# A change to a kernel

A Trainium2 kernel in Tile for eight cores. Each change is traced through the code before it is run; then its result is given, and at the end why.

## The inputs

From the reference program:

~~~python
kernel_name = 'mk_macaron_d1_jaxref_r8_867f2d'
_drawn_inputs = setup_float32
def setup_float32(seed: int=0):
    np.random.seed(seed)
    _w = jnp.asarray
    def _L0_attn_setup():
        import jax, jax.numpy as jnp
        import numpy as np
        B, L, D = (2, 256, 128)
        H, HD = (16, 64)
        LD = 32
        key = jax.random.key(0)
        ks = jax.random.split(key, 6)
        s = lambda fan_in: 1.0 / np.sqrt(fan_in)
        x_bld = jax.random.normal(ks[0], (B, L, D), dtype=jnp.float32)
        Wq = jax.random.normal(ks[1], (D, H, HD), dtype=jnp.float32) * s(D)
        Wkv_down = jax.random.normal(ks[2], (D, LD), dtype=jnp.float32) * s(D)
        Wk_up = jax.random.normal(ks[3], (LD, H, HD), dtype=jnp.float32) * s(LD)
        Wv_up = jax.random.normal(ks[4], (LD, H, HD), dtype=jnp.float32) * s(LD)
        Wout = jax.random.normal(ks[5], (H, HD, D), dtype=jnp.float32) * s(H * HD)
        return {'x_bld': x_bld, 'Wq': Wq, 'Wkv_down': Wkv_down, 'Wk_up': Wk_up, 'Wv_up': Wv_up, 'Wout': Wout}
    _L0_attn_in = _L0_attn_setup()
    def _L0_ffn_setup():
        import jax, jax.numpy as jnp
        import numpy as np
        INT4_QMAX = 7.0
        def simulate_quantize_int4(w):
            scale = jnp.max(jnp.abs(w)) / INT4_QMAX
            q = jnp.clip(jnp.round(w / scale), -8.0, 7.0)
            return q * scale
        key = jax.random.key(0)
        k_x, k_w, k_bias, k_a, k_b = jax.random.split(key, 5)
        d_in, features, rank = (128, 128, 16)
        x = jax.random.normal(k_x, (4, 1024, d_in), dtype=jnp.float32)
        kernel = jax.random.normal(k_w, (d_in, features), dtype=jnp.float32)
        bias = jax.random.normal(k_bias, (features,), dtype=jnp.float32)
        a = jax.random.normal(k_a, (d_in, rank), dtype=jnp.float32) * (1.0 / np.sqrt(d_in))
        b = jax.random.normal(k_b, (rank, features), dtype=jnp.float32) * 0.01
        return {'x': x, 'kernel': kernel, 'bias': bias, 'a': a, 'b': b}
    _L0_ffn_in = _L0_ffn_setup()
    _d = {'L0_attn_x_bld': _L0_attn_in['x_bld'], 'L0_attn_Wq': _L0_attn_in['Wq'], 'L0_attn_Wkv_down': _L0_attn_in['Wkv_down'], 'L0_attn_Wk_up': _L0_attn_in['Wk_up'], 'L0_attn_Wv_up': _L0_attn_in['Wv_up'], 'L0_attn_Wout': _L0_attn_in['Wout'], 'L0_ffn_kernel': _L0_ffn_in['kernel'], 'L0_ffn_bias': _L0_ffn_in['bias'], 'L0_ffn_a': _L0_ffn_in['a'], 'L0_ffn_b': _L0_ffn_in['b']}
    _x0 = _d['L0_attn_x_bld']
    _d['L0_attn_x_bld'] = jax.random.normal(jax.random.fold_in(jax.random.key(0), 1), (16, 512, 128), dtype=_x0.dtype)
    del _x0
    return _d
def setup_float32(seed=0):
    import zlib
    import numpy as np
    out = dict(_drawn_inputs(seed))
    spreads = {}
    factors = {'L0_ffn_a': 8.0, 'L0_ffn_b': 8.0}
    for name, (base, spread) in spreads.items():
        noise = np.random.default_rng([zlib.crc32(name.encode()), seed]).standard_normal(out[name].shape)
        drawn = base * np.exp(spread * noise) if base else spread * noise
        out[name] = jnp.asarray(drawn.astype(out[name].dtype))
    for name, factor in factors.items():
        out[name] = (out[name] * factor).astype(out[name].dtype)
    return out
def setup_inputs():
    return {k: jnp.asarray(v).astype(jnp.bfloat16) for k, v in setup_float32(0).items()}
~~~

## The kernel

This version passes the check below.

~~~python
import concourse.bass as bass
from concourse import mybir
BF = mybir.dt.bfloat16
F32 = mybir.dt.float32
ALU = mybir.AluOpType
ACTF = mybir.ActivationFunctionType
AX = mybir.AxisListType
NB, L, D = 2, 512, 128
NT = 8
H, HD, LD = 16, 64, 32
MAGIC = 12582912.0
R7 = 0.14285714924335479736328125
def input_shard_spec():
    return {"L0_attn_x_bld": (("core_a", "core_b", "hbm"), None, None)}
def kernel(tc, ins, outs):
    nc = tc.nc
    out = outs[0]
    x = ins["L0_attn_x_bld"]
    Wq, Wkv = ins["L0_attn_Wq"], ins["L0_attn_Wkv_down"]
    Wk, Wv, Wo = ins["L0_attn_Wk_up"], ins["L0_attn_Wv_up"], ins["L0_attn_Wout"]
    kern, bias, la, lb = ins["L0_ffn_kernel"], ins["L0_ffn_bias"], ins["L0_ffn_a"], ins["L0_ffn_b"]
    V, S, G, PE = nc.vector, nc.scalar, nc.gpsimd, nc.tensor
    with tc.sbuf_pool(name="cst", bufs=1) as cst, \
         tc.sbuf_pool(name="wk", bufs=2) as wk, \
         tc.sbuf_pool(name="pp", bufs=3) as pp, \
         tc.psum_pool(name="ps", bufs=2) as ps, \
         tc.psum_pool(name="py", bufs=2) as py, \
         tc.psum_pool(name="pm", bufs=2) as pm:
        x_sb = cst.tile([128, NT, D], BF, name="x_sb")
        xv = x.rearrange("b (t p) d -> p (b t) d", p=128)
        kern_sb = cst.tile([128, 128], BF, name="kern_sb")
        nc.sync.dma_start(out=kern_sb[:], in_=kern[:, :])
        nc.sync.dma_start(out=x_sb[:, 0:4, :], in_=xv[:, 0:4, :])
        wq_sb = cst.tile([128, 8, 128], BF, name="wq_sb")
        S.dma_start(out=wq_sb[:], in_=Wq.rearrange("d (p two) k -> d p (two k)", two=2))
        wk_sb = cst.tile([32, 8, 128], BF, name="wk_sb")
        S.dma_start(out=wk_sb[:], in_=Wk.rearrange("c (p two) k -> c p (two k)", two=2))
        a_sb = cst.tile([128, 16], BF, name="a_sb")
        nc.sync.dma_start(out=a_sb[:], in_=la[:, :])
        b_sb = cst.tile([16, 128], BF, name="b_sb")
        nc.sync.dma_start(out=b_sb[:], in_=lb[:, :])
        wkv_sb = cst.tile([128, 32], BF, name="wkv_sb")
        nc.sync.dma_start(out=wkv_sb[:], in_=Wkv[:, :])
        bias_bc = cst.tile([128, 128], BF, name="bias_bc")
        nc.sync.dma_start(out=bias_bc[:], in_=bias.rearrange("(o f) -> o f", o=1).to_broadcast((128, 128)))
        nc.sync.dma_start(out=x_sb[:, 4:8, :], in_=xv[:, 4:8, :])
        wv_sb = cst.tile([32, 8, 128], BF, name="wv_sb")
        S.dma_start(out=wv_sb[:], in_=Wv.rearrange("c (p two) k -> c p (two k)", two=2))
        wo_sb = cst.tile([128, 8, 128], BF, name="wo_sb")
        S.dma_start(out=wo_sb[:], in_=Wo.rearrange("(p two) k o -> (two k) p o", two=2))
        mhalf = cst.tile([128, 4], F32, name="mhalf")
        G.memset(mhalf[:], -0.5)
        ones = cst.tile([128, 128], BF, name="ones")
        G.memset(ones[:], 1.0)
        ident = cst.tile([128, 128], BF, name="ident")
        G.affine_select(out=ident[:], in_=ones[:], pattern=[[-1, 128]], base=0, channel_multiplier=1,
                        compare_op=ALU.is_equal, fill=0.0)
        wkT = cst.tile([128, 8, 2, 32], BF, name="wkT")
        G.memset(wkT[:], 0.0)
        wvT = cst.tile([128, 8, 128], BF, name="wvT")
        G.memset(wvT[:], 0.0)
        v1 = cst.tile([128, NT, 33], BF, name="v1")
        G.memset(v1[:], 1.0)
        amax = cst.tile([128, 1], BF, name="amax")
        V.tensor_reduce(out=amax[:], in_=kern_sb[:], axis=AX.X, op=ALU.max, apply_absolute_value=True)
        pa = pm.tile([1, 128], BF, name="pa", tag="m")
        PE.transpose(pa[:], amax[:], ident[:])
        gmax = cst.tile([1, 1], BF, name="gmax")
        V.tensor_reduce(out=gmax[:], in_=pa[:], axis=AX.X, op=ALU.max)
        pg = pm.tile([128, 1], F32, name="pg", tag="m")
        PE.matmul(pg[:], ones[0:1, :], gmax[:], start=True, stop=True)
        gm = cst.tile([128, 1], F32, name="gm")
        V.tensor_copy(gm[:], pg[:])
        s0 = cst.tile([128, 1], F32, name="s0")
        V.tensor_scalar(out=s0[:], in0=gm[:], scalar1=R7, scalar2=None, op0=ALU.mult)
        e0 = cst.tile([128, 1], F32, name="e0")
        V.scalar_tensor_tensor(out=e0[:], in0=s0[:], scalar=-8.0, in1=gm[:], op0=ALU.mult, op1=ALU.add)
        V.tensor_tensor(out=e0[:], in0=e0[:], in1=s0[:], op=ALU.add)
        scale = cst.tile([128, 1], F32, name="scale")
        V.scalar_tensor_tensor(out=scale[:], in0=e0[:], scalar=R7, in1=s0[:], op0=ALU.mult, op1=ALU.add)
        rinv = cst.tile([128, 1], F32, name="rinv")
        V.reciprocal(rinv[:], scale[:])
        shi_b = cst.tile([128, 1], BF, name="shi_b")
        V.tensor_copy(shi_b[:], scale[:])
        nhi = cst.tile([128, 1], F32, name="nhi")
        V.tensor_scalar(out=nhi[:], in0=shi_b[:], scalar1=-1.0, scalar2=None, op0=ALU.mult)
        nlo = cst.tile([128, 1], F32, name="nlo")
        V.tensor_tensor(out=nlo[:], in0=shi_b[:], in1=scale[:], op=ALU.subtract)
        q0 = cst.tile([128, 128], F32, name="q0")
        q1 = cst.tile([128, 128], F32, name="q1")
        rs1 = cst.tile([128, 128], F32, name="rs1")
        V.tensor_scalar(out=q0[:], in0=kern_sb[:], scalar1=rinv[:], scalar2=384.0, op0=ALU.mult, op1=ALU.add)
        V.tensor_scalar(out=q0[:], in0=q0[:], scalar1=-384.0, scalar2=None, op0=ALU.add)
        V.scalar_tensor_tensor(out=rs1[:], in0=q0[:], scalar=nhi[:], in1=kern_sb[:], op0=ALU.mult, op1=ALU.add)
        V.scalar_tensor_tensor(out=rs1[:], in0=q0[:], scalar=nlo[:], in1=rs1[:], op0=ALU.mult, op1=ALU.add)
        V.scalar_tensor_tensor(out=q1[:], in0=rs1[:], scalar=rinv[:], in1=q0[:], op0=ALU.mult, op1=ALU.add)
        V.tensor_scalar(out=q1[:], in0=q1[:], scalar1=MAGIC, scalar2=-MAGIC, op0=ALU.add, op1=ALU.add)
        V.tensor_scalar(out=q1[:], in0=q1[:], scalar1=-8.0, scalar2=7.0, op0=ALU.max, op1=ALU.min)
        hs = cst.tile([128, 1], F32, name="hs")
        V.tensor_scalar(out=hs[:], in0=scale[:], scalar1=0.5, scalar2=None, op0=ALU.mult)
        pat = pm.tile([16, 128], BF, name="pat", tag="m")
        PE.transpose(pat[:], a_sb[:], ident[:])
        aT = cst.tile([16, 128], BF, name="aT")
        S.mul(aT[:], pat[:], 0.5)
        pab = pm.tile([128, 128], F32, name="pab", tag="m")
        PE.matmul(pab[:], aT[:], b_sb[:], start=True, stop=True)
        weff = cst.tile([128, 128], BF, name="weff")
        V.scalar_tensor_tensor(out=weff[:], in0=q1[:], scalar=hs[:], in1=pab[:], op0=ALU.mult, op1=ALU.add)
        hb = cst.tile([128, 128], F32, name="hb")
        G.tensor_scalar(out=hb[:], in0=bias_bc[:], scalar1=0.5, scalar2=None, op0=ALU.mult)
        wqT = cst.tile([128, 8, 128], BF, name="wqT")
        for half in range(2):
            pt = pm.tile([128, 4, 128], BF, name="pt", tag="m")
            for i in range(4):
                PE.transpose(pt[:, i, :], wq_sb[:, half * 4 + i, :], ident[:])
            S.copy(wqT[:, half * 4:half * 4 + 4, :], pt[:])
        pk = pm.tile([128, 8, 32], BF, name="pk", tag="m")
        for i in range(8):
            PE.transpose(pk[:, i, :], wk_sb[:, i, :], ident[0:32, 0:32])
        S.copy(wkT[0:64, :, 0, :], pk[0:64, :, :])
        S.copy(wkT[64:128, :, 1, :], pk[64:128, :, :])
        pw = pm.tile([128, 8, 64], F32, name="pw", tag="m")
        for i in range(8):
            PE.matmul(pw[:, i, :], wqT[:, i, :], wkT[:, i, :, :], start=(i == 0), stop=(i == 7), skip_group_check=True)
        wqk = cst.tile([128, 4, 128], BF, name="wqk")
        S.copy(wqk[:], pw[:].rearrange("p (g i) c -> p g (i c)", g=4))
        wkv4 = cst.tile([128, 4, 32], BF, name="wkv4")
        for r in range(4):
            G.tensor_copy(wkv4[:, r, :], wkv_sb[:])
        wvo = cst.tile([128, 4, 128], BF, name="wvo")
        def prep_wvo():
            pv = pm.tile([128, 8, 32], BF, name="pv", tag="m")
            for i in range(8):
                PE.transpose(pv[:, i, :], wv_sb[:, i, :], ident[0:32, 0:32])
            for par in range(2):
                for hh in range(2):
                    V.tensor_copy(
                        wvT[hh * 64:hh * 64 + 64, par::2, par * 64 + hh * 32:par * 64 + hh * 32 + 32],
                        pv[hh * 64:hh * 64 + 64, par::2, :])
            po = pm.tile([128, 4, 128], F32, name="po", tag="m")
            for i in range(8):
                PE.matmul(po[:, i // 2, :], wvT[:, i, :], wo_sb[:, i, :], start=(i == 0), stop=(i == 7),
                          skip_group_check=True)
            V.tensor_copy(wvo[:], po[:])
        x1 = cst.tile([128, NT, D], F32, name="x1")
        xpb = cst.tile([128, NT, D], F32, name="xpb")
        x1nT = cst.tile([128, NT, 128], BF, name="x1nT")
        latT = cst.tile([128, NT, 128], BF, name="latT")
        qT = cst.tile([128, NB, 4, 512], BF, name="qT")
        r_all = cst.tile([128, NT, 16], F32, name="r_all")
        def layernorm(src, n, dst):
            st = wk.tile([128, 4, 6], F32, name="st")
            mv = wk.tile([128, 4, 2], F32, name="mv")
            rs = wk.tile([128, 4], F32, name="rs")
            for i in range(n):
                V.bn_stats(out=st[:, i, :], in_=src[:, i, :])
                V.bn_aggr(out=mv[:, i, :], in_=st[:, i, :])
            ve = wk.tile([128, 4], F32, name="ve")
            G.tensor_scalar(out=ve[:, 0:n], in0=mv[:, 0:n, 1], scalar1=1e-5, scalar2=None, op0=ALU.add)
            G.tensor_tensor(out=rs[:, 0:n], in0=ve[:, 0:n], in1=mhalf[:, 0:n], op=ALU.pow)
            for i in range(n):
                V.tensor_scalar(out=dst[:, i, :], in0=src[:, i, :], scalar1=mv[:, i, 0:1], scalar2=rs[:, i:i + 1],
                                op0=ALU.subtract, op1=ALU.mult)
        def front(b):
            ts = slice(b * 4, b * 4 + 4)
            cp = S.copy if b == 0 else V.tensor_copy
            G.tensor_tensor(out=xpb[:, ts, :], in0=x_sb[:, ts, :], in1=hb[:].unsqueeze(1).to_broadcast((128, 4, 128)), op=ALU.add)
            xn = wk.tile([128, 4, 128], BF, name="xn")
            layernorm(x_sb[:, ts, :], 4, xn)
            pt = pm.tile([128, 4, 128], BF, name="ptx", tag="m")
            for i in range(4):
                PE.transpose(pt[:, i, :], xn[:, i, :], ident[:])
            xnT = wk.tile([128, 4, 128], BF, name="xnT")
            cp(xnT[:], pt[:])
            pf = pm.tile([128, 4, 128], F32, name="pf", tag="m")
            for i in range(4):
                PE.matmul(pf[:, i, :], xnT[:, i, :], weff[:], start=(i == 0), stop=(i == 3), skip_group_check=True)
            V.tensor_tensor(out=x1[:, ts, :], in0=pf[:], in1=xpb[:, ts, :], op=ALU.add)
            xn2 = wk.tile([128, 4, 128], BF, name="xn2")
            layernorm(x1[:, ts, :], 4, xn2)
            pt2 = pm.tile([128, 4, 128], BF, name="pt2", tag="m")
            for i in range(4):
                PE.transpose(pt2[:, i, :], xn2[:, i, :], ident[:])
            cp(x1nT[:, ts, :], pt2[:])
            xT = x1nT[:, ts, :].rearrange("p t c -> p (t c)")
            pl = pm.tile([128, 512], F32, name="pl", tag="m")
            PE.matmul(pl[:], wkv4[:].rearrange("p a c -> p (a c)"), xT, start=True, stop=True)
            cp(latT[:, ts, :], pl[:].rearrange("p (t c) -> p t c", t=4))
            for g in range(4):
                pq = pm.tile([128, 512], F32, name="pq", tag="m")
                PE.matmul(pq[:], wqk[:, g, :], xT, start=True, stop=True)
                cp(qT[:, b, g, :], pq[:])
            pvv = pm.tile([128, 4, 32], F32, name="pvv", tag="m")
            for i in range(4):
                PE.matmul(pvv[:, i, :], x1nT[:, b * 4 + i, :], wkv_sb[:], start=(i == 0), stop=(i == 3), skip_group_check=True)
            V.tensor_copy(v1[:, ts, 0:32], pvv[:])
        def attn(b, qt):
            t = b * 4 + qt
            yn = wk.tile([128, 4, 4, 32], BF, name="yn")
            for jp in range(2):
                y = py.tile([128, 4, 2, 33], F32, name="y")
                for kb in range(qt + 1):
                    s = ps.tile([128, 2, 4, 128], F32, name="s")
                    for jj in range(2):
                        j = jp * 2 + jj
                        PE.matmul(s[:, jj, :, :], latT[32 * j:32 * j + 32, b * 4 + kb, :],
                                  qT[32 * j:32 * j + 32, b, :, qt * 128:qt * 128 + 128], start=True, stop=True)
                    p = pp.tile([128, 2, 4, 128], BF, name="p")
                    S.activation(p[:], s[:], ACTF.Exp, scale=0.125)
                    if kb == qt:
                        G.affine_select(out=p[:], in_=p[:], pattern=[[0, 8], [1, 128]], base=0, channel_multiplier=-1,
                                        compare_op=ALU.is_ge, fill=0.0)
                    for g in range(4):
                        for jj in range(2):
                            first = kb == 0 and g == 0 and jj == 0
                            last = kb == qt and g == 3 and jj == 1
                            PE.matmul(y[:, g, jj, :], p[:, jj, g, :], v1[:, b * 4 + kb, :], start=first, stop=last,
                                      skip_group_check=True)
                rr = r_all[:, t, jp * 8:jp * 8 + 8].rearrange("p (g j) -> p g j", g=4)
                V.reciprocal(rr, y[:, :, :, 32])
                V.tensor_tensor(out=yn[:, :, jp * 2:jp * 2 + 2, :], in0=y[:, :, :, 0:32],
                                in1=rr.unsqueeze(3).to_broadcast((128, 4, 2, 32)), op=ALU.mult)
            return yn
        def tail(b, qt, yn):
            t = b * 4 + qt
            pt = pm.tile([128, 4, 128], BF, name="pty", tag="m")
            for g in range(4):
                PE.transpose(pt[:, g, :], yn[:, g, :, :].rearrange("p a c -> p (a c)"), ident[:])
            ynT = wk.tile([128, 4, 128], BF, name="ynT")
            V.tensor_copy(ynT[:], pt[:])
            po = pm.tile([128, 128], F32, name="pox", tag="m")
            for g in range(4):
                PE.matmul(po[:], ynT[:, g, :], wvo[:, g, :], start=(g == 0), stop=(g == 3))
            x2 = wk.tile([128, 1, 128], F32, name="x2")
            V.tensor_tensor(out=x2[:, 0, :], in0=po[:], in1=x1[:, t, :], op=ALU.add)
            x2b = wk.tile([128, 128], F32, name="x2b")
            G.tensor_tensor(out=x2b[:], in0=x2[:, 0, :], in1=hb[:], op=ALU.add)
            xn3 = wk.tile([128, 1, 128], BF, name="xn3")
            layernorm(x2, 1, xn3)
            pt3 = pm.tile([128, 128], BF, name="pt3", tag="m")
            PE.transpose(pt3[:], xn3[:, 0, :], ident[:])
            xT3 = wk.tile([128, 128], BF, name="xT3")
            V.tensor_copy(xT3[:], pt3[:])
            pf = pm.tile([128, 128], F32, name="pf3", tag="m")
            PE.matmul(pf[:], xT3[:], weff[:], start=True, stop=True)
            V.tensor_tensor(out=osb[:, t, :], in0=pf[:], in1=x2b[:], op=ALU.add)
        osb = cst.tile([128, NT, D], BF, name="osb")
        recv = cst.tile([128, 8, NT, D], BF, name="recv")
        front(0)
        prep_wvo()
        front(1)
        ov = out.rearrange("(r b) (t p) d -> p r (b t) d", r=8, p=128)
        groups = [list(range(8))]
        with tc.collective(replica_groups=groups, shared_outs=[recv[:]], sems=2) as cc:
            for b in range(2):
                for qt in range(4):
                    tail(b, qt, attn(b, qt))
                inc = cc.remote_dma_broadcast_einops(recv[:, :, b * 4:b * 4 + 4, :], osb[:, b * 4:b * 4 + 4, :],
                                                     remote_sem=cc.sems[b], repeat="R p t c -> S p R t c")
                cc.wait_inc(cc.sems[b], inc, acquire=[recv[:, :, b * 4:b * 4 + 4, :]])
                for r in range(8):
                    nc.sync.dma_start(out=ov[:, r, b * 4:b * 4 + 4, :], in_=recv[:, r, b * 4:b * 4 + 4, :])
~~~

## The check

Each version is built for the chip and then run in the instruction-level simulator with its race detector on. The run must end, and the outputs must be finite and agree with the reference within bounds. A version can fail by a data race, a semaphore race, a deadlock, NaN or inf, wrong values, a read of memory that it has not written, or a refusal by the build. The simulator fills memory that was never written with NaN and refuses most reads of bytes that still belong to an earlier tile. Tile gives a tile its slot at its first write; tiles of one tag take their slots in the order in which the code first writes them, while other ready work may be reordered; a deadlock over slots is found when the kernel is built.

## Change 1, to the kernel above

~~~diff
--- before.py
+++ after.py
@@ -5,9 +5,7 @@
 ALU = mybir.AluOpType
 ACTF = mybir.ActivationFunctionType
 AX = mybir.AxisListType
-NB, L, D = 2, 512, 128
 NT = 8
-H, HD, LD = 16, 64, 32
 MAGIC = 12582912.0
 R7 = 0.14285714924335479736328125
 def input_shard_spec():
@@ -22,114 +20,135 @@
     V, S, G, PE = nc.vector, nc.scalar, nc.gpsimd, nc.tensor
     with tc.sbuf_pool(name="cst", bufs=1) as cst, \
          tc.sbuf_pool(name="wk", bufs=2) as wk, \
-         tc.sbuf_pool(name="pp", bufs=3) as pp, \
+         tc.sbuf_pool(name="pp", bufs=6) as pp, \
          tc.psum_pool(name="ps", bufs=2) as ps, \
          tc.psum_pool(name="py", bufs=2) as py, \
          tc.psum_pool(name="pm", bufs=2) as pm:
-        x_sb = cst.tile([128, NT, D], BF, name="x_sb")
+        def m_tile(shape, dt, name):
+            return pm.tile(shape, dt, name=name, tag="m")
+        x_sb = cst.tile([128, NT, 128], BF, name="x_sb")
         xv = x.rearrange("b (t p) d -> p (b t) d", p=128)
         kern_sb = cst.tile([128, 128], BF, name="kern_sb")
+        wq_sb = cst.tile([128, 8, 128], BF, name="wq_sb")
+        wk_sb = cst.tile([32, 8, 128], BF, name="wk_sb")
+        a_sb = cst.tile([128, 16], BF, name="a_sb")
+        b_sb = cst.tile([16, 128], BF, name="b_sb")
+        wkv_sb = cst.tile([128, 32], BF, name="wkv_sb")
+        bias_bc = cst.tile([128, 128], BF, name="bias_bc")
+        wv_sb = cst.tile([32, 8, 128], BF, name="wv_sb")
+        wo_sb = cst.tile([128, 8, 128], BF, name="wo_sb")
         nc.sync.dma_start(out=kern_sb[:], in_=kern[:, :])
-        nc.sync.dma_start(out=x_sb[:, 0:4, :], in_=xv[:, 0:4, :])
-        wq_sb = cst.tile([128, 8, 128], BF, name="wq_sb")
-        S.dma_start(out=wq_sb[:], in_=Wq.rearrange("d (p two) k -> d p (two k)", two=2))
-        wk_sb = cst.tile([32, 8, 128], BF, name="wk_sb")
+        S.dma_start(out=x_sb[:, 0:4, :], in_=xv[:, 0:4, :])
+        nc.sync.dma_start(out=wq_sb[:], in_=Wq.rearrange("d (p two) k -> d p (two k)", two=2))
         S.dma_start(out=wk_sb[:], in_=Wk.rearrange("c (p two) k -> c p (two k)", two=2))
-        a_sb = cst.tile([128, 16], BF, name="a_sb")
         nc.sync.dma_start(out=a_sb[:], in_=la[:, :])
-        b_sb = cst.tile([16, 128], BF, name="b_sb")
         nc.sync.dma_start(out=b_sb[:], in_=lb[:, :])
-        wkv_sb = cst.tile([128, 32], BF, name="wkv_sb")
         nc.sync.dma_start(out=wkv_sb[:], in_=Wkv[:, :])
-        bias_bc = cst.tile([128, 128], BF, name="bias_bc")
         nc.sync.dma_start(out=bias_bc[:], in_=bias.rearrange("(o f) -> o f", o=1).to_broadcast((128, 128)))
         nc.sync.dma_start(out=x_sb[:, 4:8, :], in_=xv[:, 4:8, :])
-        wv_sb = cst.tile([32, 8, 128], BF, name="wv_sb")
-        S.dma_start(out=wv_sb[:], in_=Wv.rearrange("c (p two) k -> c p (two k)", two=2))
-        wo_sb = cst.tile([128, 8, 128], BF, name="wo_sb")
-        S.dma_start(out=wo_sb[:], in_=Wo.rearrange("(p two) k o -> (two k) p o", two=2))
-        mhalf = cst.tile([128, 4], F32, name="mhalf")
-        G.memset(mhalf[:], -0.5)
+        nc.sync.dma_start(out=wv_sb[:], in_=Wv.rearrange("c (p two) k -> c p (two k)", two=2))
+        nc.sync.dma_start(out=wo_sb[:], in_=Wo.rearrange("(p two) k o -> (two k) p o", two=2))
         ones = cst.tile([128, 128], BF, name="ones")
+        ident = cst.tile([128, 128], BF, name="ident")
         G.memset(ones[:], 1.0)
-        ident = cst.tile([128, 128], BF, name="ident")
         G.affine_select(out=ident[:], in_=ones[:], pattern=[[-1, 128]], base=0, channel_multiplier=1,
                         compare_op=ALU.is_equal, fill=0.0)
         wkT = cst.tile([128, 8, 2, 32], BF, name="wkT")
         G.memset(wkT[:], 0.0)
-        wvT = cst.tile([128, 8, 128], BF, name="wvT")
-        G.memset(wvT[:], 0.0)
+        wkvZ = cst.tile([128, 4, 128], BF, name="wkvZ")
+        G.memset(wkvZ[:], 0.0)
+        eps = cst.tile([128, 1], F32, name="eps")
+        G.memset(eps[:], 1e-5)
         v1 = cst.tile([128, NT, 33], BF, name="v1")
         G.memset(v1[:], 1.0)
-        amax = cst.tile([128, 1], BF, name="amax")
-        V.tensor_reduce(out=amax[:], in_=kern_sb[:], axis=AX.X, op=ALU.max, apply_absolute_value=True)
-        pa = pm.tile([1, 128], BF, name="pa", tag="m")
-        PE.transpose(pa[:], amax[:], ident[:])
-        gmax = cst.tile([1, 1], BF, name="gmax")
-        V.tensor_reduce(out=gmax[:], in_=pa[:], axis=AX.X, op=ALU.max)
-        pg = pm.tile([128, 1], F32, name="pg", tag="m")
-        PE.matmul(pg[:], ones[0:1, :], gmax[:], start=True, stop=True)
-        gm = cst.tile([128, 1], F32, name="gm")
-        V.tensor_copy(gm[:], pg[:])
-        s0 = cst.tile([128, 1], F32, name="s0")
-        V.tensor_scalar(out=s0[:], in0=gm[:], scalar1=R7, scalar2=None, op0=ALU.mult)
-        e0 = cst.tile([128, 1], F32, name="e0")
-        V.scalar_tensor_tensor(out=e0[:], in0=s0[:], scalar=-8.0, in1=gm[:], op0=ALU.mult, op1=ALU.add)
-        V.tensor_tensor(out=e0[:], in0=e0[:], in1=s0[:], op=ALU.add)
-        scale = cst.tile([128, 1], F32, name="scale")
-        V.scalar_tensor_tensor(out=scale[:], in0=e0[:], scalar=R7, in1=s0[:], op0=ALU.mult, op1=ALU.add)
-        rinv = cst.tile([128, 1], F32, name="rinv")
-        V.reciprocal(rinv[:], scale[:])
-        shi_b = cst.tile([128, 1], BF, name="shi_b")
-        V.tensor_copy(shi_b[:], scale[:])
-        nhi = cst.tile([128, 1], F32, name="nhi")
-        V.tensor_scalar(out=nhi[:], in0=shi_b[:], scalar1=-1.0, scalar2=None, op0=ALU.mult)
-        nlo = cst.tile([128, 1], F32, name="nlo")
-        V.tensor_tensor(out=nlo[:], in0=shi_b[:], in1=scale[:], op=ALU.subtract)
-        q0 = cst.tile([128, 128], F32, name="q0")
-        q1 = cst.tile([128, 128], F32, name="q1")
-        rs1 = cst.tile([128, 128], F32, name="rs1")
-        V.tensor_scalar(out=q0[:], in0=kern_sb[:], scalar1=rinv[:], scalar2=384.0, op0=ALU.mult, op1=ALU.add)
-        V.tensor_scalar(out=q0[:], in0=q0[:], scalar1=-384.0, scalar2=None, op0=ALU.add)
-        V.scalar_tensor_tensor(out=rs1[:], in0=q0[:], scalar=nhi[:], in1=kern_sb[:], op0=ALU.mult, op1=ALU.add)
-        V.scalar_tensor_tensor(out=rs1[:], in0=q0[:], scalar=nlo[:], in1=rs1[:], op0=ALU.mult, op1=ALU.add)
-        V.scalar_tensor_tensor(out=q1[:], in0=rs1[:], scalar=rinv[:], in1=q0[:], op0=ALU.mult, op1=ALU.add)
-        V.tensor_scalar(out=q1[:], in0=q1[:], scalar1=MAGIC, scalar2=-MAGIC, op0=ALU.add, op1=ALU.add)
-        V.tensor_scalar(out=q1[:], in0=q1[:], scalar1=-8.0, scalar2=7.0, op0=ALU.max, op1=ALU.min)
-        hs = cst.tile([128, 1], F32, name="hs")
-        V.tensor_scalar(out=hs[:], in0=scale[:], scalar1=0.5, scalar2=None, op0=ALU.mult)
-        pat = pm.tile([16, 128], BF, name="pat", tag="m")
-        PE.transpose(pat[:], a_sb[:], ident[:])
-        aT = cst.tile([16, 128], BF, name="aT")
-        S.mul(aT[:], pat[:], 0.5)
-        pab = pm.tile([128, 128], F32, name="pab", tag="m")
-        PE.matmul(pab[:], aT[:], b_sb[:], start=True, stop=True)
+        mhalf = cst.tile([128, 4], F32, name="mhalf")
+        G.memset(mhalf[:], -0.5)
+        cen = cst.tile([128, 128], BF, name="cen")
+        G.tensor_scalar(out=cen[:], in0=ident[:], scalar1=-1.0 / 128, scalar2=None, op0=ALU.add)
+        wvT = cst.tile([128, 8, 128], BF, name="wvT")
+        x1 = cst.tile([128, NT, 128], BF, name="x1")
+        xpb = cst.tile([128, NT, 128], F32, name="xpb")
+        x1nT = cst.tile([128, NT, 128], BF, name="x1nT")
+        latZ = cst.tile([128, NT, 4, 128], BF, name="latZ")
+        qT = cst.tile([128, 2, 4, 512], BF, name="qT")
+        r_all = cst.tile([128, NT, 16], F32, name="r_all")
         weff = cst.tile([128, 128], BF, name="weff")
-        V.scalar_tensor_tensor(out=weff[:], in0=q1[:], scalar=hs[:], in1=pab[:], op0=ALU.mult, op1=ALU.add)
+        wc = cst.tile([128, 128], BF, name="wc")
         hb = cst.tile([128, 128], F32, name="hb")
-        G.tensor_scalar(out=hb[:], in0=bias_bc[:], scalar1=0.5, scalar2=None, op0=ALU.mult)
-        wqT = cst.tile([128, 8, 128], BF, name="wqT")
-        for half in range(2):
-            pt = pm.tile([128, 4, 128], BF, name="pt", tag="m")
-            for i in range(4):
-                PE.transpose(pt[:, i, :], wq_sb[:, half * 4 + i, :], ident[:])
-            S.copy(wqT[:, half * 4:half * 4 + 4, :], pt[:])
-        pk = pm.tile([128, 8, 32], BF, name="pk", tag="m")
-        for i in range(8):
-            PE.transpose(pk[:, i, :], wk_sb[:, i, :], ident[0:32, 0:32])
-        S.copy(wkT[0:64, :, 0, :], pk[0:64, :, :])
-        S.copy(wkT[64:128, :, 1, :], pk[64:128, :, :])
-        pw = pm.tile([128, 8, 64], F32, name="pw", tag="m")
-        for i in range(8):
-            PE.matmul(pw[:, i, :], wqT[:, i, :], wkT[:, i, :, :], start=(i == 0), stop=(i == 7), skip_group_check=True)
         wqk = cst.tile([128, 4, 128], BF, name="wqk")
-        S.copy(wqk[:], pw[:].rearrange("p (g i) c -> p g (i c)", g=4))
-        wkv4 = cst.tile([128, 4, 32], BF, name="wkv4")
-        for r in range(4):
-            G.tensor_copy(wkv4[:, r, :], wkv_sb[:])
         wvo = cst.tile([128, 4, 128], BF, name="wvo")
-        def prep_wvo():
-            pv = pm.tile([128, 8, 32], BF, name="pv", tag="m")
+        osb = cst.tile([128, NT, 128], BF, name="osb")
+        recv = cst.tile([128, 8, NT, 128], BF, name="recv")
+        def weights_quant():
+            small = lambda n: cst.tile([128, 1], F32, name=n)
+            amax = cst.tile([128, 1], BF, name="amax")
+            V.tensor_reduce(out=amax[:], in_=kern_sb[:], axis=AX.X, op=ALU.max, apply_absolute_value=True)
+            pa = m_tile([1, 128], BF, "pa")
+            PE.transpose(pa[:], amax[:], ident[:])
+            yield
+            gmax = cst.tile([1, 1], BF, name="gmax")
+            V.tensor_reduce(out=gmax[:], in_=pa[:], axis=AX.X, op=ALU.max)
+            pg = m_tile([128, 1], F32, "pg")
+            PE.matmul(pg[:], ones[0:1, :], gmax[:], start=True, stop=True)
+            yield
+            rg, gm, s0, e0, e1, scale = small("rg"), small("gm"), small("s0"), small("e0"), small("e1"), small("scale")
+            rinv, d0, d1, nd, hs = small("rinv"), small("d0"), small("d1"), small("nd"), small("hs")
+            q0 = cst.tile([128, 128], F32, name="q0")
+            q1 = cst.tile([128, 128], F32, name="q1")
+            V.tensor_copy(gm[:], pg[:])
+            V.reciprocal(rg[:], pg[:])
+            V.tensor_scalar(out=s0[:], in0=gm[:], scalar1=R7, scalar2=None, op0=ALU.mult)
+            V.tensor_scalar(out=rinv[:], in0=rg[:], scalar1=7.0, scalar2=None, op0=ALU.mult)
+            V.scalar_tensor_tensor(out=e0[:], in0=s0[:], scalar=-8.0, in1=gm[:], op0=ALU.mult, op1=ALU.add)
+            V.tensor_scalar(out=q0[:], in0=kern_sb[:], scalar1=rinv[:], scalar2=384.0, op0=ALU.mult, op1=ALU.add)
+            V.tensor_tensor(out=e1[:], in0=e0[:], in1=s0[:], op=ALU.add)
+            V.tensor_scalar(out=q0[:], in0=q0[:], scalar1=-384.0, scalar2=None, op0=ALU.add)
+            V.scalar_tensor_tensor(out=scale[:], in0=e1[:], scalar=R7, in1=s0[:], op0=ALU.mult, op1=ALU.add)
+            V.scalar_tensor_tensor(out=d0[:], in0=scale[:], scalar=-8.0, in1=gm[:], op0=ALU.mult, op1=ALU.add)
+            V.tensor_scalar(out=hs[:], in0=scale[:], scalar1=0.5, scalar2=None, op0=ALU.mult)
+            V.tensor_tensor(out=d1[:], in0=d0[:], in1=scale[:], op=ALU.add)
+            V.tensor_tensor(out=nd[:], in0=d1[:], in1=rg[:], op=ALU.mult)
+            V.scalar_tensor_tensor(out=q1[:], in0=q0[:], scalar=nd[:], in1=q0[:], op0=ALU.mult, op1=ALU.add)
+            V.tensor_scalar(out=q1[:], in0=q1[:], scalar1=MAGIC, scalar2=-MAGIC, op0=ALU.add, op1=ALU.add)
+            V.tensor_scalar(out=q1[:], in0=q1[:], scalar1=-8.0, scalar2=7.0, op0=ALU.max, op1=ALU.min)
+            yield
+            pat = m_tile([16, 128], BF, "pat")
+            PE.transpose(pat[:], a_sb[:], ident[:])
+            aT = cst.tile([16, 128], BF, name="aT")
+            S.mul(aT[:], pat[:], 0.5)
+            pab = m_tile([128, 128], F32, "pab")
+            PE.matmul(pab[:], aT[:], b_sb[:], start=True, stop=True)
+            V.scalar_tensor_tensor(out=weff[:], in0=q1[:], scalar=hs[:], in1=pab[:], op0=ALU.mult, op1=ALU.add)
+            yield
+            G.tensor_scalar(out=hb[:], in0=bias_bc[:], scalar1=0.5, scalar2=None, op0=ALU.mult)
+            pc = m_tile([128, 128], F32, "pc")
+            PE.matmul(pc[:], cen[:], weff[:], start=True, stop=True)
+            S.copy(wc[:], pc[:])
+            yield
+        def weights_qk():
+            wqT = cst.tile([128, 8, 128], BF, name="wqT")
+            pk = m_tile([128, 8, 32], BF, "pk")
+            for i in range(8):
+                PE.transpose(pk[:, i, :], wk_sb[:, i, :], ident[0:32, 0:32])
+            S.copy(wkT[0:64, :, 0, :], pk[0:64, :, :])
+            S.copy(wkT[64:128, :, 1, :], pk[64:128, :, :])
+            yield
+            for half in range(2):
+                pt = m_tile([128, 4, 128], BF, "pt")
+                for i in range(4):
+                    PE.transpose(pt[:, i, :], wq_sb[:, half * 4 + i, :], ident[:])
+                S.copy(wqT[:, half * 4:half * 4 + 4, :], pt[:])
+                yield
+            for r in range(4):
+                G.tensor_copy(wkvZ[:, r, 32 * r:32 * r + 32], wkv_sb[:])
+            pw = m_tile([128, 8, 64], F32, "pw")
+            for i in range(8):
+                PE.matmul(pw[:, i, :], wqT[:, i, :], wkT[:, i, :, :], start=(i == 0), stop=(i == 7), skip_group_check=True)
+            S.copy(wqk[:], pw[:].rearrange("p (g i) c -> p g (i c)", g=4))
+            yield
+        def weights_vo():
+            G.memset(wvT[:], 0.0)
+            pv = m_tile([128, 8, 32], BF, "pv")
             for i in range(8):
                 PE.transpose(pv[:, i, :], wv_sb[:, i, :], ident[0:32, 0:32])
             for par in range(2):
@@ -137,124 +156,201 @@
                     V.tensor_copy(
                         wvT[hh * 64:hh * 64 + 64, par::2, par * 64 + hh * 32:par * 64 + hh * 32 + 32],
                         pv[hh * 64:hh * 64 + 64, par::2, :])
-            po = pm.tile([128, 4, 128], F32, name="po", tag="m")
+            yield
+            po = m_tile([128, 4, 128], F32, "po")
             for i in range(8):
                 PE.matmul(po[:, i // 2, :], wvT[:, i, :], wo_sb[:, i, :], start=(i == 0), stop=(i == 7),
                           skip_group_check=True)
             V.tensor_copy(wvo[:], po[:])
-        x1 = cst.tile([128, NT, D], F32, name="x1")
-        xpb = cst.tile([128, NT, D], F32, name="xpb")
-        x1nT = cst.tile([128, NT, 128], BF, name="x1nT")
-        latT = cst.tile([128, NT, 128], BF, name="latT")
-        qT = cst.tile([128, NB, 4, 512], BF, name="qT")
-        r_all = cst.tile([128, NT, 16], F32, name="r_all")
-        def layernorm(src, n, dst):
+            yield
+        def stats(src, n, fast):
             st = wk.tile([128, 4, 6], F32, name="st")
             mv = wk.tile([128, 4, 2], F32, name="mv")
             rs = wk.tile([128, 4], F32, name="rs")
             for i in range(n):
                 V.bn_stats(out=st[:, i, :], in_=src[:, i, :])
+            for i in range(n):
                 V.bn_aggr(out=mv[:, i, :], in_=st[:, i, :])
             ve = wk.tile([128, 4], F32, name="ve")
-            G.tensor_scalar(out=ve[:, 0:n], in0=mv[:, 0:n, 1], scalar1=1e-5, scalar2=None, op0=ALU.add)
-            G.tensor_tensor(out=rs[:, 0:n], in0=ve[:, 0:n], in1=mhalf[:, 0:n], op=ALU.pow)
+            if fast:
+                S.activation(ve[:, 0:n], mv[:, 0:n, 1], ACTF.Ln, bias=eps[:])
+                S.activation(rs[:, 0:n], ve[:, 0:n], ACTF.Exp, scale=-0.5)
+            else:
+                G.tensor_scalar(out=ve[:, 0:n], in0=mv[:, 0:n, 1], scalar1=1e-5, scalar2=None, op0=ALU.add)
+                G.tensor_tensor(out=rs[:, 0:n], in0=ve[:, 0:n], in1=mhalf[:, 0:n], op=ALU.pow)
+            return mv, rs
+        def apply(src, mv, rs, n, dst):
             for i in range(n):
                 V.tensor_scalar(out=dst[:, i, :], in0=src[:, i, :], scalar1=mv[:, i, 0:1], scalar2=rs[:, i:i + 1],
                                 op0=ALU.subtract, op1=ALU.mult)
-        def front(b):
-            ts = slice(b * 4, b * 4 + 4)
-            cp = S.copy if b == 0 else V.tensor_copy
-            G.tensor_tensor(out=xpb[:, ts, :], in0=x_sb[:, ts, :], in1=hb[:].unsqueeze(1).to_broadcast((128, 4, 128)), op=ALU.add)
-            xn = wk.tile([128, 4, 128], BF, name="xn")
-            layernorm(x_sb[:, ts, :], 4, xn)
-            pt = pm.tile([128, 4, 128], BF, name="ptx", tag="m")
-            for i in range(4):
-                PE.transpose(pt[:, i, :], xn[:, i, :], ident[:])
+        def front(t0, n, head):
+            b, c0 = t0 // 4, (t0 % 4) * 128
+            ts = slice(t0, t0 + n)
+            N = n * 128
+            cp = S.copy if head else V.tensor_copy
+            pt = m_tile([128, n, 128], BF, "ptx")
             xnT = wk.tile([128, 4, 128], BF, name="xnT")
-            cp(xnT[:], pt[:])
-            pf = pm.tile([128, 4, 128], F32, name="pf", tag="m")
-            for i in range(4):
-                PE.matmul(pf[:, i, :], xnT[:, i, :], weff[:], start=(i == 0), stop=(i == 3), skip_group_check=True)
-            V.tensor_tensor(out=x1[:, ts, :], in0=pf[:], in1=xpb[:, ts, :], op=ALU.add)
+            mv, rs = stats(x_sb[:, ts, :], n, head)
+            yield
+            if head:
+                xn = wk.tile([128, 4, 128], BF, name="xn")
+                apply(x_sb[:, ts, :], mv, rs, n, xn)
+            for i in range(n):
+                PE.transpose(pt[:, i, :], xn[:, i, :] if head else x_sb[:, t0 + i, :], ident[:])
+            cp(xnT[:, 0:n, :], pt[:])
+            yield
+            G.tensor_tensor(out=xpb[:, ts, :], in0=x_sb[:, ts, :], in1=hb[:].unsqueeze(1).to_broadcast((128, n, 128)), op=ALU.add)
+            pf = m_tile([128, n, 128], F32, "pf")
+            for i in range(n):
+                PE.matmul(pf[:, i, :], xnT[:, i, :], weff[:] if head else wc[:], start=(i == 0), stop=(i == n - 1),
+                          skip_group_check=True)
+            if head:
+                V.tensor_tensor(out=x1[:, ts, :], in0=pf[:], in1=xpb[:, ts, :], op=ALU.add)
+            else:
+                for i in range(n):
+                    V.scalar_tensor_tensor(out=x1[:, t0 + i, :], in0=pf[:, i, :], scalar=rs[:, i:i + 1],
+                                           in1=xpb[:, t0 + i, :], op0=ALU.mult, op1=ALU.add)
+            yield
             xn2 = wk.tile([128, 4, 128], BF, name="xn2")
-            layernorm(x1[:, ts, :], 4, xn2)
-            pt2 = pm.tile([128, 4, 128], BF, name="pt2", tag="m")
-            for i in range(4):
+            mv, rs = stats(x1[:, ts, :], n, head)
+            yield
+            apply(x1[:, ts, :], mv, rs, n, xn2)
+            pt2 = m_tile([128, n, 128], BF, "pt2")
+            for i in range(n):
                 PE.transpose(pt2[:, i, :], xn2[:, i, :], ident[:])
             cp(x1nT[:, ts, :], pt2[:])
+            yield
             xT = x1nT[:, ts, :].rearrange("p t c -> p (t c)")
-            pl = pm.tile([128, 512], F32, name="pl", tag="m")
-            PE.matmul(pl[:], wkv4[:].rearrange("p a c -> p (a c)"), xT, start=True, stop=True)
-            cp(latT[:, ts, :], pl[:].rearrange("p (t c) -> p t c", t=4))
+            if n == 1:
+                pl = m_tile([128, 4, 128], F32, "pl")
+                for j in range(4):
+                    PE.matmul(pl[:, j, :], wkvZ[:, j, :], xT, start=(j == 0), stop=(j == 3), skip_group_check=True)
+                cp(latZ[:, t0, :, :], pl[:])
+                pq = m_tile([128, 4, 128], F32, "pq")
+                for g in range(4):
+                    PE.matmul(pq[:, g, :], wqk[:, g, :], xT, start=(g == 0), stop=(g == 3), skip_group_check=True)
+                V.tensor_copy(qT[:, b, :, c0:c0 + N], pq[:])
+            else:
+                for j in range(4):
+                    pl = m_tile([128, n, 128], F32, "pl")
+                    PE.matmul(pl[:], wkvZ[:, j, :], xT, start=True, stop=True)
+                    V.tensor_copy(latZ[:, ts, j, :], pl[:])
+                    yield
+                    pq = m_tile([128, N], F32, "pq")
+                    PE.matmul(pq[:], wqk[:, j, :], xT, start=True, stop=True)
+                    V.tensor_copy(qT[:, b, j, c0:c0 + N], pq[:])
+                    yield
+            pvv = m_tile([128, n, 32], F32, "pvv")
+            for i in range(n):
+                PE.matmul(pvv[:, i, :], x1nT[:, t0 + i, :], wkv_sb[:], start=(i == 0), stop=(i == n - 1), skip_group_check=True)
+            V.tensor_copy(v1[:, ts, 0:32], pvv[:])
+            yield
+        def tail(b, qt, yn, last):
+            t = b * 4 + qt
+            pt = m_tile([128, 4, 128], BF, "pty")
             for g in range(4):
-                pq = pm.tile([128, 512], F32, name="pq", tag="m")
-                PE.matmul(pq[:], wqk[:, g, :], xT, start=True, stop=True)
-                cp(qT[:, b, g, :], pq[:])
-            pvv = pm.tile([128, 4, 32], F32, name="pvv", tag="m")
-            for i in range(4):
-                PE.matmul(pvv[:, i, :], x1nT[:, b * 4 + i, :], wkv_sb[:], start=(i == 0), stop=(i == 3), skip_group_check=True)
-            V.tensor_copy(v1[:, ts, 0:32], pvv[:])
-        def attn(b, qt):
+                PE.transpose(pt[:, g, :], yn[:, g, :, :].rearrange("p a c -> p (a c)"), ident[:])
+            ynT = wk.tile([128, 4, 128], BF, name="ynT")
+            V.tensor_copy(ynT[:], pt[:])
+            yield
+            po = m_tile([128, 128], F32, "pox")
+            for g in range(4):
+                PE.matmul(po[:], ynT[:, g, :], wvo[:, g, :], start=(g == 0), stop=(g == 3))
+            x2 = wk.tile([128, 1, 128], BF, name="x2")
+            V.tensor_tensor(out=x2[:, 0, :], in0=po[:], in1=x1[:, t, :], op=ALU.add)
+            yield
+            x2b = wk.tile([128, 128], F32, name="x2b")
+            pt3 = m_tile([128, 128], BF, "pt3")
+            PE.transpose(pt3[:], x2[:, 0, :], ident[:])
+            xT3 = wk.tile([128, 128], BF, name="xT3")
+            V.tensor_copy(xT3[:], pt3[:])
+            mv, rs = stats(x2, 1, last)
+            G.tensor_tensor(out=x2b[:], in0=x2[:, 0, :], in1=hb[:], op=ALU.add)
+            yield
+            pf = m_tile([128, 128], F32, "pf3")
+            PE.matmul(pf[:], xT3[:], wc[:], start=True, stop=True)
+            V.scalar_tensor_tensor(out=osb[:, t, :], in0=pf[:], scalar=rs[:, 0:1], in1=x2b[:], op0=ALU.mult, op1=ALU.add)
+            yield
+        def drain(*gens):
+            gens = list(gens)
+            while gens:
+                for g in list(gens):
+                    if next(g, 0) == 0:
+                        gens.remove(g)
+        order = [(0, 0), (0, 1), (0, 2), (0, 3), (1, 3), (1, 2), (1, 1), (1, 0)]
+        chunks = []
+        for b, qt in order:
+            for jp in range(2):
+                kbs = [qt] + list(range(qt))
+                for i, kb in enumerate(kbs):
+                    chunks.append((b, qt, jp, kb, i == 0, i == len(kbs) - 1))
+        state = {}
+        bg = []
+        def emit_S(c):
+            b, qt, jp, kb, first, last = c
+            s = ps.tile([128, 2, 4, 128], F32, name="s")
+            for jj in range(2):
+                PE.matmul(s[:, jj, :, :], latZ[:, b * 4 + kb, jp * 2 + jj, :],
+                          qT[:, b, :, qt * 128:qt * 128 + 128], start=True, stop=True)
+            p = pp.tile([128, 2, 4, 128], BF, name="p")
+            S.activation(p[:], s[:], ACTF.Exp, scale=0.125)
+            if kb == qt:
+                G.affine_select(out=p[:], in_=p[:], pattern=[[0, 8], [1, 128]], base=0, channel_multiplier=-1,
+                                compare_op=ALU.is_ge, fill=0.0)
+            return p
+        def emit_AV(c, p):
+            b, qt, jp, kb, first, last = c
             t = b * 4 + qt
-            yn = wk.tile([128, 4, 4, 32], BF, name="yn")
-            for jp in range(2):
-                y = py.tile([128, 4, 2, 33], F32, name="y")
-                for kb in range(qt + 1):
-                    s = ps.tile([128, 2, 4, 128], F32, name="s")
-                    for jj in range(2):
-                        j = jp * 2 + jj
-                        PE.matmul(s[:, jj, :, :], latT[32 * j:32 * j + 32, b * 4 + kb, :],
-                                  qT[32 * j:32 * j + 32, b, :, qt * 128:qt * 128 + 128], start=True, stop=True)
-                    p = pp.tile([128, 2, 4, 128], BF, name="p")
-                    S.activation(p[:], s[:], ACTF.Exp, scale=0.125)
-                    if kb == qt:
-                        G.affine_select(out=p[:], in_=p[:], pattern=[[0, 8], [1, 128]], base=0, channel_multiplier=-1,
-                                        compare_op=ALU.is_ge, fill=0.0)
-                    for g in range(4):
-                        for jj in range(2):
-                            first = kb == 0 and g == 0 and jj == 0
-                            last = kb == qt and g == 3 and jj == 1
-                            PE.matmul(y[:, g, jj, :], p[:, jj, g, :], v1[:, b * 4 + kb, :], start=first, stop=last,
-                                      skip_group_check=True)
+            if first:
+                state["y", t, jp] = py.tile([128, 4, 2, 33], F32, name="y")
+                if jp == 0:
+                    state["yn", t] = wk.tile([128, 4, 4, 32], BF, name="yn")
+            y, yn = state["y", t, jp], state["yn", t]
+            for g in range(4):
+                for jj in range(2):
+                    PE.matmul(y[:, g, jj, :], p[:, jj, g, :], v1[:, b * 4 + kb, :],
+                              start=first and g == 0 and jj == 0, stop=last and g == 3 and jj == 1,
+                              skip_group_check=True)
+            if last:
                 rr = r_all[:, t, jp * 8:jp * 8 + 8].rearrange("p (g j) -> p g j", g=4)
                 V.reciprocal(rr, y[:, :, :, 32])
                 V.tensor_tensor(out=yn[:, :, jp * 2:jp * 2 + 2, :], in0=y[:, :, :, 0:32],
                                 in1=rr.unsqueeze(3).to_broadcast((128, 4, 2, 32)), op=ALU.mult)
-            return yn
-        def tail(b, qt, yn):
-            t = b * 4 + qt
-            pt = pm.tile([128, 4, 128], BF, name="pty", tag="m")
-            for g in range(4):
-                PE.transpose(pt[:, g, :], yn[:, g, :, :].rearrange("p a c -> p (a c)"), ident[:])
-            ynT = wk.tile([128, 4, 128], BF, name="ynT")
-            V.tensor_copy(ynT[:], pt[:])
-            po = pm.tile([128, 128], F32, name="pox", tag="m")
-            for g in range(4):
-                PE.matmul(po[:], ynT[:, g, :], wvo[:, g, :], start=(g == 0), stop=(g == 3))
-            x2 = wk.tile([128, 1, 128], F32, name="x2")
-            V.tensor_tensor(out=x2[:, 0, :], in0=po[:], in1=x1[:, t, :], op=ALU.add)
-            x2b = wk.tile([128, 128], F32, name="x2b")
-            G.tensor_tensor(out=x2b[:], in0=x2[:, 0, :], in1=hb[:], op=ALU.add)
-            xn3 = wk.tile([128, 1, 128], BF, name="xn3")
-            layernorm(x2, 1, xn3)
-            pt3 = pm.tile([128, 128], BF, name="pt3", tag="m")
-            PE.transpose(pt3[:], xn3[:, 0, :], ident[:])
-            xT3 = wk.tile([128, 128], BF, name="xT3")
-            V.tensor_copy(xT3[:], pt3[:])
-            pf = pm.tile([128, 128], F32, name="pf3", tag="m")
-            PE.matmul(pf[:], xT3[:], weff[:], start=True, stop=True)
-            V.tensor_tensor(out=osb[:, t, :], in0=pf[:], in1=x2b[:], op=ALU.add)
-        osb = cst.tile([128, NT, D], BF, name="osb")
-        recv = cst.tile([128, 8, NT, D], BF, name="recv")
-        front(0)
-        prep_wvo()
-        front(1)
+                if jp == 1:
+                    bg.append(("tail", t, tail(b, qt, yn, t == 4)))
+        def bg_step(k=1):
+            for _ in range(k):
+                while bg:
+                    if next(bg[0][2], 0) == 0:
+                        done.append(bg.pop(0)[1])
+                        continue
+                    break
+        done = []
+        def need(t):
+            while any(kind == "front" and t in tt for kind, tt, _ in bg):
+                bg_step()
         ov = out.rearrange("(r b) (t p) d -> p r (b t) d", r=8, p=128)
-        groups = [list(range(8))]
-        with tc.collective(replica_groups=groups, shared_outs=[recv[:]], sems=2) as cc:
+        with tc.collective(replica_groups=[list(range(8))], shared_outs=[recv[:]], sems=2) as cc:
+            drain(weights_quant(), front(0, 1, True), weights_qk())
+            bg.append(("front", (1,), front(1, 1, False)))
+            bg.append(("front", (2, 3), front(2, 2, False)))
+            bg.append(("w", (), weights_vo()))
+            bg.append(("front", (4, 5, 6, 7), front(4, 4, False)))
+            pend = []
+            LAG = 2
+            for i, c in enumerate(chunks):
+                need(c[0] * 4 + c[1])
+                p = emit_S(c)
+                pend.append((c, p))
+                if len(pend) > LAG:
+                    emit_AV(*pend.pop(0))
+                bg_step(2)
+            while pend:
+                emit_AV(*pend.pop(0))
+                bg_step(2)
+            while bg:
+                bg_step()
             for b in range(2):
-                for qt in range(4):
-                    tail(b, qt, attn(b, qt))
                 inc = cc.remote_dma_broadcast_einops(recv[:, :, b * 4:b * 4 + 4, :], osb[:, b * 4:b * 4 + 4, :],
                                                      remote_sem=cc.sems[b], repeat="R p t c -> S p R t c")
                 cc.wait_inc(cc.sems[b], inc, acquire=[recv[:, :, b * 4:b * 4 + 4, :]])
~~~

### Trace

1. The diff in order.
 - Constants: `NB, L, D`, `H, HD, LD` are removed. `pp` goes from 3 to 6 slots. A helper `m_tile` allocates from `pm`, tag "m".
 - Loads: all destination tiles are declared first; several DMAs move between the sync and scalar queues.
 - Constants in SBUF: `wkvZ`, `eps`, `cen` are new; `weff`, `wc`, `hb`, `wqk`, `wvo` are declared early, without a write.
 - Weight preparation becomes the generators `weights_quant`, `weights_qk`, `weights_vo`.
 - `layernorm` splits into `stats` and `apply`, with an Ln/Exp form on ScalarE.
 - `front(t0, n, head)` and `tail` become generators; `latT` becomes `latZ`, zero-padded by head slot; `x1` becomes bf16.
 - `drain`, `bg`, `need`, `emit_S`, `emit_AV` issue the work. Both broadcasts come after all compute.

2. PSUM space. `s` is 2·4·128·4 = 4096 B, two banks, two slots: 4 banks. `y` is 4·2·33·4 = 1056 B, one bank, two slots: 2 banks. The largest "m" tile is 4·128·4 = 2048 B, two slots: 2 banks. The total is 8 banks, which fits.

3. Loads. Each tile of the load block has a DMA that writes it: `kern_sb`, `x_sb` in halves, `wq_sb`, `wk_sb`, `a_sb`, `b_sb`, `wkv_sb`, `bias_bc`, `wv_sb`, `wo_sb`. Nothing is dropped. `nc.sync` and `S` are both legal issuers.

4. New constants. `cen` reads `ident` after `G.affine_select` wrote it. `eps` is memset before `stats` uses it as `bias=eps[:]`. `wkvZ` is memset whole, then `wkvZ[:, r, 32 * r:32 * r + 32]` is filled in `weights_qk`. The names without a writer at this point are `weff`, `wc`, `hb`, `wqk`, `wvo`; their first writes lie inside generators, so trace order decides whether they precede the reads.

5. How `drain` orders the code. The loop is `for g in list(gens): if next(g, 0) == 0`. A bare `yield` gives None, and None == 0 is false, so each round advances every generator by one yield, in the order `weights_quant`, `front(0, 1, True)`, `weights_qk`.

 Segments of `weights_quant`: 1, up to `PE.transpose(pa[:], ...)`; 2, up to the `pg` matmul; 3, the scalar chain and `q1`; 4, `pat`, `pab` and the write of `weff`; 5, `G.tensor_scalar(out=hb[:], ...)`, `pc`, `S.copy(wc[:], pc[:])`.

 Segments of `front` with `head`: 1, `stats(x_sb...)`; 2, `apply`, transposes, `cp(xnT...)`; 3, `xpb` and `pf` with the `x1` add; 4, the second `stats`; 5, `x1nT`; 6, `pl`, `pq`, `pvv`.

6. Rounds by hand.
 - Round 1: `pa` is transposed; `front` computes statistics of tile 0; `pk` is written and copied.
 - Round 2: `gmax` and `pg`; `front` writes `ptx` and `xnT`; half 0 of `wqT`.
 - Round 3: quant segment 3 ends with `q1` clipped and yields. It has not touched `weff` or `hb`. Then `front` segment 3 issues `G.tensor_tensor(out=xpb[:, ts, :], in0=x_sb[:, ts, :], in1=hb[:]...)`, followed by `PE.matmul(pf[:, i, :], xnT[:, i, :], weff[:] if head else wc[:], ...)` with `head` True.
 - Round 4: `V.scalar_tensor_tensor(out=weff[:], ...)` is issued.
 - Round 5: `hb[:]` is written.

 Question: is there any earlier write of `hb` or `weff`? In the new code `hb` is written only in segment 5 of `weights_quant`, and `weff` only in segment 4. Neither is memset. The pool `cst` has bufs=1 and each name is its own tile, so no earlier generation supplies data.

7. Could the reordering of ready work put the writes first? Dependencies follow code order. A read traced before the write gives a write-after-read edge: the writer of `hb` waits for the `xpb` add, and the writer of `weff` waits for the `pf` matmul. Reordering therefore cannot supply the data. On top of that, a tile gets its slot at its first write, so both reads address a tile that has no slot yet. The read is of never-written memory on every schedule.

8. Remaining places, briefly. `front` segment 6 reads `wkvZ` and `wqk` in round 6, while `weights_qk` fills them in its fourth segment, round 4; that order holds. Later fronts use `wc`, issued by the end of `drain`.

9. "m" slots in `drain`. `pa` is held over round 1 and freed by `gmax` before `pg` is written; `pk` is freed by its two copies within its segment. `pg` is held over the end of round 2, while `ptx` and `pt` pass through the other slot one after the other, each with its copy in the same segment. No cycle appears.

10. `yn` has two slots. The first write of `yn` for t=2 is in the emission of chunk 8, at i=10. Tail 0 is queued behind `weights_vo` and `front(4, 4, False)`, whose 14 yields run to about i=13. So the code writes the third `yn` before the code that reads the first. Tail 0 does not need the third `yn`, and other ready work may be reordered, so its transposes can run and free the slot. Whether the scheduler does so is not decided by the printed lines; it ranks below step 6.

11. Mathematics of the split norm. `wc` is (I − 1/128)·`weff`, since `cen` is symmetric; multiplying raw x and scaling by `rs` gives the normalised product. `latZ` has zeros outside rows 32j, so a full 128-row contraction with `qT` picks head j. Both are sound.

12. The broadcasts read `osb` after all tails, and `cc.wait_inc` on `cc.sems[b]` keeps its form. No new wait is added.

13. Weighing. The certain fault is in round 3 of `drain`: `hb` is read by the `xpb` add and `weff` by the `pf` matmul, while their writers are issued in rounds 5 and 4. The slot trouble of step 10 is only possible. NaN would be only a consequence of the unwritten read. The forecast is a failure by a read of memory that was never written.

Verdict before the run: it reads memory that it has not written, or goes out of bounds (chance of passing: 3 in 100).

### Result

The version read memory that it had not written, or went out of bounds.

~~~text
concourse.bass_interp.WorkerFailure: Worker process crashed during simulation: 1 (exit code 1), 2 (exit code 1), 3 (exit code 1), 4 (exit code 1), 5 (exit code 1), 6 (exit code 1), 7 (exit code 1), 8 (exit code 1)
Worker 1 raised RuntimeError: Attempt to read data for sbuf tensor hb_158 (id: 33) accessed memory that's uninitialized
(The other workers' errors are in this exception's `raised`, and on stderr.)
~~~

## Trying a fix

Step 6 found it: `hb` in the message is the tile that the `xpb` add reads in round 3 and segment 5 of `weights_quant` writes in round 5; `weff` is one round late likewise. Both writes must precede `front` segment 3, so `weights_quant` must issue both by round 3.

~~~diff
--- before.py
+++ after.py
@@ -112,5 +112,5 @@
             V.tensor_scalar(out=q1[:], in0=q1[:], scalar1=MAGIC, scalar2=-MAGIC, op0=ALU.add, op1=ALU.add)
             V.tensor_scalar(out=q1[:], in0=q1[:], scalar1=-8.0, scalar2=7.0, op0=ALU.max, op1=ALU.min)
-            yield
+            G.tensor_scalar(out=hb[:], in0=bias_bc[:], scalar1=0.5, scalar2=None, op0=ALU.mult)
             pat = m_tile([16, 128], BF, "pat")
             PE.transpose(pat[:], a_sb[:], ident[:])
@@ -121,5 +121,4 @@
             V.scalar_tensor_tensor(out=weff[:], in0=q1[:], scalar=hs[:], in1=pab[:], op0=ALU.mult, op1=ALU.add)
             yield
-            G.tensor_scalar(out=hb[:], in0=bias_bc[:], scalar1=0.5, scalar2=None, op0=ALU.mult)
             pc = m_tile([128, 128], F32, "pc")
             PE.matmul(pc[:], cen[:], weff[:], start=True, stop=True)
~~~

`drain` advances `weights_quant` first, so round 3 now issues `hb` and `weff` before `front` reads them. `pat` and `pab` enter tag "m" after the reads of `pg`, each is read in the same segment, and no space total changes. The risk left is the two slots of `yn`: the third is written before tail 0 is traced. Tail 0 does not depend on it, so reordering should free the slot, but a deadlock at the build is possible. Chance of passing: 66 in 100.

The patched version passed the check.

The pass confirms that writing `hb` and `weff` in round 3 suffices; the patched version was not run on a chip. It cures the fault, giving up one `yield` and so one interleaving point in `drain`. "`weights_quant` must issue both by round 3" is too strong: holding `front` back until both are written would also do. The two-slot `yn` doubt closes for the build, since that order is unchanged.

## Why change 1 failed

The code decides the case, with the message: here the bytes of `hb` and `weff` must be written by an instruction issued before their first reader, and handing out a tile with `cst.tile` writes nothing. A writer that comes later in code order is made to wait for the reader. The `weff` read is the same fault, which the first run does not report. In the original kernel straight-line code wrote both tiles before `front(0)`.

A chip would be harmed too: by the code, `xpb` and `x1` of tile 0 would be computed from whatever those bytes held, and nothing recomputes them (not run).

The trace in hindsight. Step 6 decided it: its round count holds as the code has it.

Step 4 is false in "The names without a writer at this point are `weff`, `wc`, `hb`, `wqk`, `wvo`": nine more in that block have none, `wvT`, `x1`, `xpb`, `x1nT`, `latZ`, `qT`, `r_all`, `osb` and `recv`.

Step 7's "a tile that has no slot yet" gets no support from the run: the build finished and the message reports uninitialized data of a named sbuf tensor.

Step 10's counts hold (i=10, i=13). The patched version keeps that `yn` order and was built, so the doubt closes for the build.

To carry over. When straight-line preparation becomes generators advanced in turn, number the segments between `yield`s and check, round by round, that the bytes each instruction reads from a shared tile are written by an instruction issued before it, in an earlier segment or earlier in the same one.
